# A change to a kernel

A Trainium2 kernel in Tile. Each change is traced through the code before it is run; then its result is given, and at the end why.

## The kernel

This version passes the check below. Parts that the changes do not touch are left out, as marked.

~~~python
from contextlib import ExitStack
import concourse.bass as bass
import concourse.tile as tile
from concourse import mybir
from concourse._compat import with_exitstack
F32 = mybir.dt.float32
BF = mybir.dt.bfloat16
I32 = mybir.dt.int32
AF = mybir.ActivationFunctionType
ALU = mybir.AluOpType
AX = mybir.AxisListType
PSUM = bass.MemoryType.PSUM
DRAM = bass.MemoryType.DRAM
HEADS = 8
# ... lines 15 to 20 left out
def general_path(ctx: ExitStack, tc: tile.TileContext, x, src, dst, edge_attr,
                              edge_weight, Wq, bq, Wk, bk, Wv, bv, Wo, bo, lam, out):
    nc = tc.nc
    N, F = x.shape
    E = src.shape[0]
    P = 128
    NH = -(-N // P)
    NREST = N - (NH - 1) * P
    NPART, NFIN = 14, 7
# ... lines 30 to 32 left out
    B = 4
# ... lines 34 to 40 left out
    consts = ctx.enter_context(tc.tile_pool(name="consts", bufs=1))
    dram = ctx.enter_context(tc.tile_pool(name="dram", bufs=1, space=DRAM))
    q_table = dram.tile([NH * P, F], F32, name="q_table")
# ... lines 44 to 52 left out
    nc.vector.tensor_scalar(ident_hi, ident, float(P), None, op0=ALU.mult)
# ... lines 54 to 57 left out
    slots = consts.tile([P, P], BF, name="slots")
    nc.gpsimd.iota(slots, pattern=[[1, P]], base=0, channel_multiplier=0,
                   allow_small_or_imprecise_dtypes=True)
# ... lines 61 to 72 left out
    for lo in range(0, NH, NPART):
        hi = min(lo + NPART, NH - 1)
# ... lines 75 to 87 left out
    with tc.tile_pool(name="wload", bufs=2) as wload, \
            tc.tile_pool(name="wps", bufs=2, space=PSUM) as wps:
        for w, to in ((Wq, wqv[:, 0, :]), (Wv, wqv[:, 1, :]), (Wk, wk), (Wo, wo)):
            w_in = wload.tile([P, F], F32, name="w_in")
            nc.sync.dma_start(w_in, w)
            w_ps = wps.tile([P, F], F32, name="w_ps")
            nc.tensor.transpose(w_ps, w_in, ident)
            nc.scalar.copy(to, w_ps)
    edges = tc.alloc_tile_pool(name="edges", bufs=1)
# ... lines 97 to 105 left out
    with tc.tile_pool(name="prep", bufs=1) as prep:
# ... lines 107 to 135 left out
    with tc.tile_pool(name="node", bufs=2) as node, \
            tc.tile_pool(name="node_ps", bufs=2, space=PSUM) as node_ps, \
            tc.tile_pool(name="hist", bufs=4) as hist, \
            tc.tile_pool(name="hist_ps", bufs=1, space=PSUM) as hist_ps:
        for lo in range(0, NH, NPART):
# ... lines 141 to 149 left out
            for i in range(NPART):
# ... lines 151 to 155 left out
                hT = node.tile([P, P], F32, name="hT", bufs=3)
# ... lines 157 to 176 left out
        before = hist.tile([P, 1], F32, name="before", bufs=1)
        nc.vector.tensor_copy(before, before_ps)
        nc.vector.tensor_scalar(end, upto, before, None, op0=ALU.add)
        nc.vector.tensor_sub(start, end, degree)
    def to_rows(pool, at, shape, name):
        p = shape[0]
        a = pool.tile([P] + shape[1:], I32, name=name + "_a")
        b = pool.tile([P] + shape[1:], I32, name=name + "_b")
        c = pool.tile([P] + shape[1:], I32, name=name + "_c")
        nc.vector.tensor_scalar(a[:p], at, P - 1, 4, op0=ALU.bitwise_and, op1=ALU.logical_shift_left)
        nc.vector.tensor_scalar(b[:p], at, 7, C - 1, op0=ALU.logical_shift_right, op1=ALU.bitwise_and)
        nc.vector.tensor_scalar(c[:p], at, 11, 11, op0=ALU.logical_shift_right,
                                op1=ALU.logical_shift_left)
        nc.vector.tensor_tensor(a[:p], a[:p], b[:p], op=ALU.bitwise_or)
        nc.vector.tensor_tensor(a[:p], a[:p], c[:p], op=ALU.bitwise_or)
        return a
    with tc.tile_pool(name="work", bufs=3) as work, \
            tc.tile_pool(name="tables", bufs=3) as tables, \
            tc.tile_pool(name="edge_ps", bufs=1, space=PSUM) as edge_ps:
        whole = edge_attr[:J * P, :].rearrange("(p j) f -> p j f", p=P)
        table = start
        for j, nb, p in groups:
            ea = work.tile([P, B, F], F32, name="ea", bufs=4)
# ... lines 200 to 203 left out
            qq = work.tile([P, B, 2, F], F32, name="qq", bufs=4)
# ... lines 205 to 225 left out
            at = work.tile([P, 2, B], F32, name="at")
# ... lines 227 to 230 left out
                same = work.tile([P, P], F32, name="same", bufs=2)
# ... lines 232 to 240 left out
            place = work.tile([P, B], I32, name="place")
            nc.vector.tensor_add(place[:p, :nb], at[:p, 0, :nb], at[:p, 1, :nb])
            row = to_rows(work, place[:p, :nb], [p, nb], "row")
            eT_ps = edge_ps.tile([P, B, P], F32, name="eT_ps", bufs=2)
# ... lines 245 to 248 left out
            k_ps = edge_ps.tile([P, B, F], F32, name="k_ps", bufs=2)
            nc.tensor.matmul(k_ps[:p, :nb, :], ones[:, :p], bk_row[:, :nb, :], start=True, stop=False)
            for b in range(nb):
                nc.tensor.matmul(k_ps[:p, b, :], eT[:, b, :p], wk, start=False, stop=(b == nb - 1))
            prod = work.tile([P, B, 3, F], F32, name="prod", bufs=2)
            nc.vector.tensor_mul(prod[:p, :nb, 0:2, :], qq[:p, :nb, :, :],
                                 k_ps[:p, :nb, None, :].to_broadcast([p, nb, 2, F]))
            nc.vector.tensor_mul(prod[:p, :nb, 2, :], qq[:p, :nb, 0, :], qq[:p, :nb, 1, :])
            line = work.tile([P, B, R], F32, name="line")
# ... lines 258 to 260 left out
            nc.scalar.copy(line[:p, :nb, ATT], att[:p, j:j + nb])
            nc.scalar.copy(line[:p, :nb, DST:],
                           dst_f[:p, j:j + nb, None].to_broadcast([p, nb, R - DST]))
            for b in range(nb):
                put = nc.gpsimd.indirect_dma_start(
                    out=ordered, out_offset=bass.IndirectOffsetOnAxis(ap=row[:p, b:b + 1], axis=0),
# ... lines 267 to 270 left out
    W = 512
    NB = W // P
    lists = ordered.rearrange("(g s e c) r -> s e g (c r)", g=4, s=NS, e=P)
    kept = states.rearrange("(g s e c) r -> s e g c r", g=4, s=NS, e=P)
    with tc.tile_pool(name="scan", bufs=2) as scan, \
            tc.tile_pool(name="scan_ps", bufs=2, space=PSUM) as scan_ps, \
            tc.tile_pool(name="back_ps", bufs=2, space=PSUM) as back_ps:
        last_d, last_m, last_den, last_num = None, None, None, None
        for s in range(NS):
            ls = scan.tile([P, 4, C, R], F32, name="ls", bufs=3)
            nc.sync.dma_start(ls.rearrange("p g c r -> p g (c r)"), lists[s])
            for c0 in range(0, C, NB):
# ... lines 283 to 302 left out
                else:
                    nc.scalar.copy(d[:, 0:1], last_d)
                    nc.scalar.copy(m[:, 0:1], last_m)
                nc.scalar.copy(d[:, 1:], d_ps)
# ... lines 307 to 330 left out
                for i, t in enumerate((m[:, 1:], den, num)):
# ... lines 332 to 335 left out
                    nc.scalar.copy(ts[:, :, :, i, :].rearrange("p g b r -> p b g r"), t_ps)
                nc.sync.dma_start(kept[s, :, :, c0:c0 + NB, :].rearrange("e g c r -> e g (c r)"),
                                  ts.rearrange("p g b i r -> p g (b i r)"))
    with tc.tile_pool(name="ends", bufs=1) as ends, \
            tc.tile_pool(name="fin", bufs=2) as fin, \
            tc.tile_pool(name="fin_ps", bufs=2, space=PSUM) as fin_ps:
# ... lines 342 to 344 left out
        some = ends.tile([P, NH], F32, name="some")
        nc.vector.tensor_scalar(some, degree, 0.0, None, op0=ALU.is_gt)
# ... lines 347 to 355 left out
        rows = to_rows(ends, spot, [P, 4, NH], "rows")
        for lo in range(0, NH, NFIN):
            st = fin.tile([P, NFIN, 4, 3 * R], F32, name="st", bufs=3)
            for i in range(NFIN):
                for g in range(4):
                    nc.gpsimd.indirect_dma_start(
                        out=st[:, i, g, :], out_offset=None, in_=states,
                        in_offset=bass.IndirectOffsetOnAxis(ap=rows[:, g, lo + i:lo + i + 1], axis=0))
# ... lines 364 to 399 left out
            for i in range(0, NFIN, B):
# ... lines 401 to 404 left out
                hT = fin.tile([P, B, P], F32, name="hT")
                nc.scalar.copy(hT[:, :nb], h_ps[:, :nb])
                o_ps = fin_ps.tile([P, B, F], F32, name="o_ps")
                nc.tensor.matmul(o_ps[:, :nb, :], ones, bo_row[:, :nb, :], start=True, stop=False)
                for b in range(nb):
                    nc.tensor.matmul(o_ps[:, b, :], hT[:, b, :], wo, start=False, stop=(b == nb - 1))
                o = fin.tile([P, B, F], F32, name="o")
                nc.scalar.copy(o[:, :nb], o_ps[:, :nb])
# ... lines 413 to 415 left out
            hi = min(lo + NFIN, NH - 1)
            nc.sync.dma_start(node_rows(out, lo, hi), y[:, :hi - lo, :])
# ... lines 418 to 420 left out
def ordered_path(ctx: ExitStack, tc: tile.TileContext, flag, x, src, dst, edge_attr, edge_weight,
                 Wq, bq, Wk, bk, Wv, bv, Wo, bo, lam, out):
    nc = tc.nc
    N, F = x.shape
    E = src.shape[0]
    P = 128
    NI = -(-N // P)
    NP = P * NI
    BE, JN = 512, 4
    NB = -(-E // BE)
    S = 5
    T = (NB + S - 1) // S
    G = T - 1
    RB = 4
    RW = NB // RB
    RC = RB * BE
    EL = E - (NB - 1) * BE
    assert S * G + 1 == NB and NB % RB == 0 and EL % JN == 0
    W = 42
    K3 = 3 * W
    H3 = 3 * HEADS
    R = S * H3
    HEAD = 64
    NU, CU = NI // 2, 7
# ... lines 445 to 454 left out
        of = parts_of(u)
        t = -(-(UN * (u + 1) + NEAR - START * of[0]) // RATE)
        return t + 2 if len(of) == 1 and t < T else None
    def first_use(g):
        lo, hi = g * JN * P, (g + 1) * JN * P
        return min((t for t in range(G) for s in range(S)
                    if START * s + RATE * t - NEAR < hi and START * s + RATE * t + NEAR + W > lo),
# ... lines 462 to 470 left out
    assert all((t - 2) * S + 2 > (2 * i + 2) * S for i, (t, g) in enumerate(in_loop))
    dram = ctx.enter_context(tc.tile_pool(name="dram", bufs=1, space=DRAM))
    q_table = dram.tile([NP, F], F32, name="q_table")
    q3_table = dram.tile([3 * NP, F], BF, name="q3_table")
    rel_d = dram.tile([NB, BE], BF, name="rel_d")
    FB = HEAD + BE
    far_d = dram.tile([(NB + 1) * FB], BF, name="far_d")
    sums = [dram.tile([NP, 2, 2 * H3], F32, name=f"sums{i}") for i in range(S)]
    pinned = {}
    def pin(inst):
        engine = str(inst.ins.engine)
        if engine in pinned:
            tc.add_manual_dep(inst.ins, pinned[engine], mybir.DependencyInfo(
                mybir.DependencyClass.NoSync, mybir.DependencyReason.DATA), reason="in order")
        pinned[engine] = inst.ins.name
        return inst
    consts = ctx.enter_context(tc.tile_pool(name="consts", bufs=1))
    jp = consts.tile([P, P], I32, name="jp")
    pin(nc.gpsimd.iota(jp, pattern=[[1, P]], base=0, channel_multiplier=-1))
    ident = consts.tile([P, P], F32, name="ident")
    pin(nc.vector.tensor_scalar(ident, jp, 0.0, None, op0=ALU.is_equal))
# ... lines 492 to 500 left out
    pin(nc.gpsimd.iota(threes, pattern=[[3, W]], base=0, channel_multiplier=-1,
                   allow_small_or_imprecise_dtypes=True))
    nc.vector.tensor_scalar(threes, threes, 0.0, None, op0=ALU.is_le)
    nc.vector.tensor_reduce(third, threes, AX.X, ALU.add)
    before = consts.tile([P, 1], F32, name="before")
# ... lines 506 to 519 left out
    blank = jp.bitcast(F32)[:, :2 * 2 * H3]
# ... lines 521 to 524 left out
    minus_b = consts.tile([P, P], BF, name="minus_b")
    nc.vector.tensor_scalar(minus_b, ident, -1.0, None, op0=ALU.mult)
    shows = consts.tile([K4, JN, S, W], BF, name="shows")
    ends_t = [consts.tile([K4, P], BF, name=f"ends_t{i}") for i in range(2)]
    for to in ends_t:
# ... lines 530 to 533 left out
    LOOK, QQ, RAW, SOON, DRAIN = 26, 28, 24, 3, 12
    FIRST, REST = 3, 5
    AHEAD, IDX, EDGES = LOOK + FIRST, 8, 5
    ends_ab = consts.tile([P, REST * JN, 2, 2 * H3], F32, name="ends_ab")
    spare = ends_ab.rearrange("p n i c -> p (n i c)")
    firsts = spare[:, :FIRST * JN * F].rearrange("p (g j f) -> g p j f", g=FIRST, j=JN)
    base_f = spare[0:1, :T * S].rearrange("o (t s) -> o t s", s=S)
# ... lines 541 to 543 left out
    gath = edges.enter_context(tc.tile_pool(name="gath", bufs=QQ))
    load = edges.enter_context(tc.tile_pool(name="load", bufs=2))
    sources = {}
    def load_sources(t, of=slice(0, S)):
# ... lines 548 to 559 left out
        lo = t if t < G else t - 1
        return lo, slice(0, S * G) if t < G else slice(1, S * G + 1)
    def fetch(t):
        if t >= T:
            return
        at, part = block_rows(t)
        relb = None
        if t < G:
            relb = load.tile([K3, S, BE], BF, name="relb")
            pin(nc.sync.dma_start(relb, rel_d[part].rearrange("(s b) e -> s b e", b=G)
                                  [None, :, at, :].to_broadcast([K3, S, BE])))
        if t % 2 == 0:
# ... lines 572 to 574 left out
            of = bass.AP(far_d.tensor, far_d.offset + lo, [[G * FB, S], [0, H3], [1, n * FB]])
            pin(nc.sync.dma_start(fars[t // 2][:, :n].rearrange("r b f -> r (b f)"), of))
        far = fars[t // 2][:, t % 2]
        to = [mybir.EngineType.SP] if t < G - 1 else [mybir.EngineType.SP, mybir.EngineType.Activation]
# ... lines 579 to 585 left out
    def fetch_rows(t, of=range(S)):
        if t >= G:
            return
        if 0 in of:
            st[t]["win"] = load.tile([K3, S, F], BF, name="win")
        for s in of:
            pin(nc.sync.dma_start(st[t]["win"][:, s, :],
                                  q3_table[bass.ds(base_v[t][s] * 3, K3), :]))
    def fetch_edges(g):
        if g < end and g % S in EA:
            n = EA[g % S]
            ea = load.tile([P, n, JN * F], F32, name=f"ea_{n}", bufs=1)
            for i in range(n):
                eas[g + i] = ea[:, i]
            pin(nc.sync.dma_start(
                ea, edge_attr[:end * BE, :].rearrange("(s b p j) f -> p s b (j f)", s=S, b=G, p=P)
                [:, g % S:g % S + n, g // S, :]))
    ohs = {}
    def one_hots(g):
        if g < end:
            oh = ohs[g] = load.tile([K3, BE], BF, name="oh", bufs=5)
            d = st[g // S]["relb"][:, g % S, :]
            pin(nc.scalar.activation(d, d, AF.Abs, bias=before[:K3]))
            pin(nc.scalar.activation(oh, d, AF.Relu, bias=1.0, scale=-1.0))
    raw = {k: consts.tile([P, RAW, JN], F32, name=f"raw_{k}") for k in ("inv", "shift")}
    def gather(g, held=None):
        if g < end:
            qq = qqs[g] = firsts[g] if g < FIRST else gath.tile([P, JN, F], F32, name="qq")
            for j in range(JN):
                rows = pin(nc.gpsimd.indirect_dma_start(
                    out=qq[:, j, :], out_offset=None, in_=x if g < RAW else q_table,
# ... lines 617 to 619 left out
                if held is not None:
                    tc.add_manual_dep(rows.ins, held, mybir.DependencyInfo(
# ... lines 622 to 633 left out
        at = s * G * BE
# ... lines 635 to 637 left out
        n = min(T, (E - at) // BE)
        pin(nc.sync.dma_start(tops[:, :n, s:s + 1],
                              dst[None, at + BE - 1:at + (n - 1) * BE + BE:BE, None]))
    few = {}
    def fetch_few():
        few["i"] = consts.tile([2 * EL, 1], I32, name="few_i")
# ... lines 644 to 658 stand in the diff
        to = to.rearrange("p (u k) f -> p u (k f)", k=2)
        full = min(lo + n, NU - 1) - lo
        if full < n:
            pin(nc.gpsimd.memset(to[96:, full:, :], 0.0))
            pin(q.dma_start(to[:LAST, full, :],
                            x[(NU - 1) * 2 * P:, :].rearrange("(p k) f -> p (k f)", k=2)))
        pin(q.dma_start(to[:, :full, :], units(x, lo, full, F)))
    now = {}
# ... lines 667 to 677 left out
        pin(nc.scalar.activation(of, sq, AF.Sqrt, bias=eps, scale=1.0 / F))
# ... lines 679 to 682 left out
    with tc.tile_pool(name="prep", bufs=1) as prep, \
            tc.tile_pool(name="node", bufs=2) as node, \
            tc.tile_pool(name="prep_ps", bufs=2, space=PSUM) as prep_ps, \
            tc.tile_pool(name="node_ps", bufs=3, space=PSUM) as node_ps:
# ... lines 687 to 702 left out
        def load_x(of):
            for g, n in of:
                n = len(range(g * JN, min(NI, (g + n) * JN)))
                nodes_in(xq[:, g * JN:g * JN + n, :], g * 2, n // 2, nc.sync)
        load_x(runs[:1])
        load_sources(0, slice(1, S))
        pin(nc.sync.dma_start(w_in[:, 0, :], Wq))
        load_x(runs[1:2])
        load_x(runs[2:8])
        load_sources(1)
        load_x(runs[8:])
# ... lines 714 to 736 left out
        def turn_edges(of, to, which=range(RB)):
# ... lines 738 to 747 left out
            return prep.tile([P, RC], BF, name="of", tag="of")[:RW]
        due = places.bitcast(F32)
        pin(nc.gpsimd.iota(due, pattern=[[RATE, T], [START, S]], base=0, channel_multiplier=0,
                           allow_small_or_imprecise_dtypes=True))
        def near_due():
            offset = prep.tile([1, T, S], F32, name="offset", tag="terms")
# ... lines 754 to 759 left out
        def cast_dst():
            pin(nc.scalar.copy(dst_f, dst_r))
# ... lines 762 to 782 left out
        def store_far():
            rows = far_d[:NB * FB].rearrange("(r a e) -> r a e", a=RB, e=FB)
            pin(nc.sync.dma_start(rows[:, :, HEAD:], got["cuts"].rearrange("r (a e) -> r a e", a=RB)))
            pin(nc.sync.dma_start(rows[:, :, :HEAD], got["heads"]))
# ... lines 787 to 789 left out
        def turn_w(i, to):
            w_ps = prep_ps.tile([P, F], F32, name="t_ps")
            pin(nc.tensor.transpose(w_ps, w_in[:, i, :], ident))
            pin(nc.scalar.copy(to, w_ps))
# ... lines 794 to 812 left out
        def turn_h(p):
            n = len(tiles_of(p))
            h_ps = node_ps.tile([P, JN, P], F32, name="h_ps")
            for b, i in enumerate(tiles_of(p)):
                pin(nc.tensor.transpose(h_ps[:, b, :], xq[:, i, :], ident))
            hT = hTs[p] = node.tile([P, JN, P], F32, name="hT", bufs=2)
            pin(nc.scalar.copy(hT[:, :n], h_ps[:, :n]))
        def nodes_q(p):
            n, g = len(tiles_of(p)), order[p]
            q_ps = node_ps.tile([P, JN, F], F32, name="q_ps")
# ... lines 823 to 827 left out
            pin(nc.sync.dma_start(units(q_table, g * 2, n // 2, F),
                                  q.rearrange("p (u k) f -> p u (k f)", k=2)))
            del hTs[p]
# ... lines 831 to 833 left out
        def term_1(i):
            q3s[i] = node.tile([P, JN, 3, F], BF, name="q3", bufs=2)
            pin(nc.scalar.copy(q3s[i][:, :, 0, :], q_of(i)))
        def term_2(i):
            rest = rests[i] = prep_ps.tile([P, JN, F], F32, name="t_ps")
            pin(nc.tensor.matmul(rest, ident, q_of(i), start=True, stop=False))
            pin(nc.tensor.matmul(rest, minus_b, q3s[i][:, :, 0, :], start=False, stop=True))
            pin(nc.scalar.copy(q3s[i][:, :, 1, :], rest))
        def term_3(i):
            q3 = q3s.pop(i)
            pin(nc.vector.tensor_sub(q3[:, :, 2, :], rests.pop(i), q3[:, :, 1, :]))
# ... lines 845 to 848 left out
        raw["hT"], raw["q"] = {}, {}
        def raw_measure(lo, hi, g):
            if g == lo:
                now["stats"] = node.tile([P, 4 * JN, 6], F32, name="raw_stats", bufs=1)
            for j in range(JN):
                pin(nc.vector.bn_stats(now["stats"][:, (g - lo) * JN + j, :], qqs[g][:, j, :]))
            if g == hi - 1:
                n = (hi - lo) * JN
                of, by = [raw[k][:, lo:hi, :].rearrange("p g j -> p (g j)") for k in ("inv", "shift")]
                now["sum"] = sum_up(node, now["stats"][:, :n], n, of, by)
        def raw_root():
            now["root"] = root_of(*now.pop("sum"))
        def raw_invert():
            invert(*now.pop("root"))
        def raw_turn(g):
            h_ps = node_ps.tile([P, JN, P], F32, name="h_ps")
            for j in range(JN):
                pin(nc.tensor.transpose(h_ps[:, j, :], qqs[g][:, j, :], ident))
            hT = raw["hT"][g] = node.tile([P, JN, P], F32, name="hT", bufs=2)
            pin(nc.scalar.copy(hT, h_ps))
        def raw_product(g):
            q_ps = raw["q"][g] = node_ps.tile([P, JN, F], F32, name="q_ps")
            for j in range(JN):
                pin(nc.tensor.matmul(q_ps[:, j, :], raw["hT"][g][:, j, :], wq, start=(j == 0),
                                     stop=(j == JN - 1)))
        def raw_add(g):
            pin(nc.vector.tensor_add(qqs[g], raw["q"].pop(g), bq_all[:, None, :].to_broadcast([P, JN, F])))
# ... lines 876 to 881 left out
        def beside(turn, *of):
            side.setdefault(turn, []).append(of)
# ... lines 884 to 892 left out
        for lo, turn in ((0, 7), (4, 11), (8, 15), (12, 20)):
            for g in range(lo, lo + 4):
                beside(turn + g - lo, raw_measure, lo, lo + 4, g)
            beside(turn + 4, raw_root)
            beside(turn + 5, raw_invert)
# ... lines 898 to 902 left out
        def aside(turn):
            for of in side.pop(turn, []):
# ... lines 905 to 910 left out
        def measure(n):
            for at in range(done[0], min(done[0] + n, NI)):
                lo, hi = parts[0]
                if at == lo:
                    now["tiles"] = node.tile([P, 20, 6], F32, name="stats", bufs=1)
                pin(nc.vector.bn_stats(now["tiles"][:, at - lo, :], row_of(at)))
                if at == hi - 1:
                    measured.append(sum_up(node, now["tiles"][:, :hi - lo], hi - lo, inv[:, lo:hi], shift[:, lo:hi]))
                    parts.pop(0)
                done[0] = at + 1
        def settle():
            while rooted:
                invert(*rooted.pop(0))
        def ready():
            while measured:
                rooted.append(root_of(*measured.pop(0)))
        measure(8)
        ready()
        for g in range(-2, GN):
# ... lines 930 to 940 left out
            for of in range(RAW):
                turn = (5 * of - 30) // 4
                if max(turn, -2) == g:
                    gather(of, pinned[str(mybir.EngineType.PE)] if g >= 0 else None)
            aside(g)
            if g == 9:
# ... lines 947 to 953 stand in the diff
    fin = ctx.enter_context(tc.tile_pool(name="fin", bufs=2))
    def unit_in(to, u):
        to = to.rearrange("p k f -> p (k f)")
        if u < NU - 1:
            pin(nc.sync.dma_start(to, units(x, u, 1, F)[:, 0, :]))
        else:
# ... lines 960 to 964 left out
    def scores_of(ab, score):
        den, num = ab[:, :, 0, 0:H3], ab[:, :, 0, H3:]
# ... lines 967 to 970 left out
    class Nodes:
        def __init__(self, of):
            self.of = of
            self.n = 2 * len(of)
            self.h = self.hT = None
        def load_x(self, to=None):
            self.x = fin.tile([P, JN, F], F32, name="x_in", bufs=5) if to is None else to
            for i, u in enumerate(self.of):
                unit_in(self.x[:, 2 * i:2 * i + 2, :], u)
        def load_sums(self, to=None, more=None):
            self.ab = fin.tile([P, JN, 2, 2 * H3], F32, name="ab", bufs=3) if to is None else to
# ... lines 982 to 986 left out
        def load_last(self, to, q, which):
            of = [u for u in self.of if len(parts_of(u)) > which]
            if of:
                s, i = parts_of(of[0])[which], self.of.index(of[0])
                assert all(parts_of(u)[which] == s for u in of) and of == self.of[i:i + len(of)]
# ... lines 992 to 995 left out
        def normalize(self, lo, hi):
            if lo == 0 and self.h is None:
                self.h = fin.tile([P, JN, F], F32, name="h", bufs=4)
            for b in range(lo, min(hi, self.n)):
                n = column(2 * self.of[b // 2] + b % 2)
                pin(nc.scalar.activation(self.h[:, b, :], self.x[:, b, :], AF.Relu,
                                         bias=shift[:, n:n + 1], scale=inv[:, n:n + 1]))
        def scores(self):
            n = self.n
# ... lines 1005 to 1016 stand in the diff
            if bias is not None:
                self.begin_product(to, bias)
            for b in range(self.n):
                pin(nc.tensor.matmul(to[:, b, :], self.hT[:, b, :], w, start=False,
                                     stop=(b == self.n - 1)))
        def project_v(self, to):
            self.held = to
            self.product(to, bv3, wv)
        def keep_v(self, to):
            self.product(to, bv3, wv)
            self.held = self.h[:, :self.n]
            pin(nc.scalar.copy(self.held, to[:, :self.n]))
# ... lines 1029 to 1034 left out
        def project_o(self, to, begun=False):
            n = self.n
            self.product(to, None if begun else bo3, wo)
            o = self.h[:, :n]
            self.held = to
            pin(nc.scalar.activation(o, to[:, :n], AF.Copy, scale=SLOPE))
# ... lines 1041 to 1054 left out
    pairs, todo = {}, sorted((stored_at(u), u) for u in range(NU) if stored_at(u) is not None)
    for t in range(0, T - 1, 2):
        if len(todo) > 1 and todo[1][0] <= t:
            pairs[t] = Nodes([todo.pop(0)[1], todo.pop(0)[1]])
    rest, left = [], sorted([u for _, u in todo] + [u for u in range(NU) if stored_at(u) is None])
    while left:
        n = 2 if len(left) > 1 and left[1] == left[0] + 1 else 1
        rest.append(Nodes(left[:n]))
        left = left[n:]
    rest.sort(key=lambda of: -of.n)
    with tc.tile_pool(name="work", bufs=2) as work, \
            tc.tile_pool(name="scan", bufs=2) as scan, \
            tc.tile_pool(name="ps", bufs=1, space=PSUM) as ps:
        ks, eTs, qds, q_ps, lTs = {}, {}, {}, {}, {}
        def turn(g):
            eT_ps = ps.tile([P, JN, P], F32, name="eT_ps", bufs=1)
            for j in range(JN):
                pin(nc.tensor.transpose(eT_ps[:, j, :], eas[g][:, j * F:(j + 1) * F], ident))
            eT = work.tile([P, JN, P], F32, name="eT", bufs=3)
            pin(nc.scalar.copy(eT, eT_ps))
            eTs[g] = eT
        def project(g):
            k_ps = ks[g] = ps.tile([P, JN, F], F32, name="k_ps", bufs=2)
            for j in range(JN):
                pin(nc.tensor.matmul(k_ps[:, j, :], eTs[g][:, j, :], wk, start=(j == 0), stop=False))
            pin(nc.tensor.matmul(k_ps, ones3, bk3, start=False, stop=True))
            del eTs[g]
        def spread_q(g):
            s, d = g % S, st[g // S]
            qd_ps = q_ps[g] = ps.tile([P, JN, F], F32, name="qd_ps", bufs=2)
            for j in range(JN):
                pin(nc.tensor.matmul(qd_ps[:, j, :], ohs[g][:, j * P:(j + 1) * P],
# ... lines 1087 to 1093 stand in the diff
                lTs[t] = scan.tile([P, JN, S, H3], F32, name="lT", bufs=4)
            prod = work.tile([P, JN, 3, F], F32, name="prod", bufs=1)
            pin(nc.vector.tensor_mul(prod[:, :, 0, :], qqs[g], ks[g]))
            pin(nc.vector.tensor_mul(prod[:, :, 1, :], qqs[g], q_ps[g]))
            pin(nc.vector.tensor_mul(prod[:, :, 2, :], qds[g], ks[g]))
            pin(nc.vector.tensor_reduce(lTs[t][:, :, s, :],
                                        prod.rearrange("p j i (h d) -> p j (i h) d", d=DIM), AX.X,
                                        ALU.add))
            del ks[g], q_ps[g], qds[g], qqs[g]
        last = {}
        assert len(rest) <= REST
# ... lines 1105 to 1112 left out
        def small(shape, name):
            return ps.tile(shape, F32, name=name, tag="small", bufs=3)
        l_end = scan.tile([R, HEAD], F32, name="l_end", bufs=1)
        nc.vector.memset(l_end, 0.0)
        def turn_logits(t):
            l_ps = small([R, P, JN], "l_ps")
# ... lines 1119 to 1122 left out
        def turn_head(t):
            n = HEAD // JN
            h_ps = small([R, n, JN], "h_ps")
# ... lines 1126 to 1129 left out
            if t == 0:
                l_few = scan.tile([R, HEAD], F32, name="l_few", bufs=1)
                pin(nc.scalar.copy(l_few, st[t]["l_head"]))
                pin(nc.sync.dma_start(l_end[:R - H3, :], l_few[H3:, :]))
        def logits_few():
            eT_ps = small([P, EL], "few_ps")
            pin(nc.tensor.transpose(eT_ps, few["ea"], ident[:EL, :EL]))
            eT = scan.tile([P, EL], F32, name="few_eT", bufs=1)
            pin(nc.scalar.copy(eT, eT_ps))
            k_ps = small([EL, F], "few_ps")
            pin(nc.tensor.matmul(k_ps, ones3[:, :EL], b3[:, 1, :], start=True, stop=False))
            pin(nc.tensor.matmul(k_ps, eT, wk, start=False, stop=True))
            prod = work.tile([P, JN, 3, F], F32, name="prod", bufs=1)[:EL, 0]
            for i in range(2):
                pin(nc.vector.tensor_mul(prod[:, 2 * i, :], few["q"][:, i, :], k_ps))
            pin(nc.vector.tensor_mul(prod[:, 1, :], few["q"][:, 0, :], few["q"][:, 1, :]))
            l = scan.tile([EL, H3], F32, name="few_l", bufs=1)
            pin(nc.vector.tensor_reduce(l, prod.rearrange("p i (h d) -> p (i h) d", d=DIM), AX.X,
                                        ALU.add))
            l_ps = small([H3, EL], "few_ps")
            pin(nc.tensor.transpose(l_ps, l, ident[:EL, :EL]))
            lT = scan.tile([H3, EL], F32, name="few_lT", bufs=1)
            pin(nc.scalar.copy(lT, l_ps))
            pin(nc.sync.dma_start(l_end[R - H3:, :EL], lT))
        def scan_here(t):
# ... lines 1155 to 1159 left out
            pin(nc.scalar.copy(last["u"], u[:, BE - 1:]))
# ... lines 1161 to 1165 left out
        def scan_on(t):
            d = st[t]
            n = BE if t < G else HEAD
            u = gath.tile([P, JN, F], F32, name="qq")[:R].rearrange("r j f -> r (j f)")
# ... lines 1170 to 1189 left out
        def turn_max(t):
            d = st[t]
            if t == G:
                d["mT"] = small([HEAD, R], "m_ps")
                pin(nc.tensor.transpose(d["mT"], d["m"], ident[:R, :R]))
                return
            m_ps = d["mT"] = small([P, JN, R], "m_ps")
            for j in range(JN):
                pin(nc.tensor.transpose(m_ps[:, j, :], d["m"][:, j::JN], ident[:R, :R]))
        def powers(t):
            d = st[t]
            if t < G:
                mT = d["mT"].rearrange("p j (s c) -> p j s c", s=S)
                back = work.tile([P, JN, S, 2, H3], F32, name="back")
# ... lines 1204 to 1208 left out
                del lTs[t]
            else:
                back = fin.tile([P, JN, F], F32, name="x_in", bufs=5).rearrange("p j f -> p (j f)")
                back = back[:HEAD, :S * 2 * H3].rearrange("p (s i c) -> p s i c", s=S, i=2)
# ... lines 1213 to 1215 left out
        def weigh_powers(t):
            back = st[t]["weigh"]
            if t == G:
                pin(nc.vector.tensor_mul(back[:, :, 1, :], back[:, :, 0, :],
                                         att_g[:, :, None].to_broadcast([HEAD, S, H3])))
                return
            at, part = block_rows(t)
            att = st[t].get("att", att_t[:, part, :].rearrange("p (s b) j -> p j s b", b=G)[:, :, :, at:at + 1])
            pin(nc.vector.tensor_mul(back[:, :, :, 1, :], back[:, :, :, 0, :],
                                     att.to_broadcast([P, JN, S, H3])))
# ... lines 1226 to 1232 left out
        def show_ends(t):
            sel = st[t]["sel"] = work.tile([P, JN, S, W], F32, name="sel", bufs=3)
            if t == G:
                of = sel[:HEAD, 0]
                d = small([HEAD, S, W], "d_ps")
                pin(nc.tensor.matmul(d.rearrange("p s w -> p (s w)"), ends_t[3],
                                     shows_g.rearrange("k s w -> k (s w)"), start=True, stop=True))
                pin(nc.scalar.activation(of, d, AF.Abs))
                pin(nc.scalar.activation(of, of, AF.Relu, bias=1.0, scale=-1.0))
                return
            for i in range(0, JN, 2):
                bank = small([P, JN * F], "d_ps")
                d = bank[:, :2 * S * W].rearrange("p (j s w) -> p j s w", j=2, s=S)
                pin(nc.tensor.matmul(bank[:, :2 * S * W], ends_t[t % 2 if t < G - 1 else 2],
                                     shows[:, i:i + 2].rearrange("k j s w -> k (j s w)"),
                                     start=True, stop=True))
                if i and t < G - 3:
                    at, part = block_rows(t)
                    att = bank[:, 2 * S * W:2 * S * W + JN * S].rearrange("p (j s) -> p j s", j=JN)
                    st[t]["att"] = att[:, :, :, None]
                    pin(nc.tensor.matmul(att, ident, att_t[:, part, :].rearrange("p (s b) j -> p j s b", b=G)
# ... lines 1254 to 1276 stand in the diff
                                         d["back"][j][:n, s].rearrange("p i c -> p (i c)"),
                                         start=(s == 0 and j == 0), stop=(s == S - 1 and j == js - 1)))
            pin(copy(rows[:W, :S], w_ps))
            d["rows"] = [rows[:W, s, :] for s in range(S)]
        def put_rows(t, of=range(S), q=nc.sync):
            for s in of:
                first = 1 if t == 0 and s > 0 else 0
                upto = 1 if t == T - 1 and s < S - 1 else W
                pin(q.dma_start(
                    sums[s][first:NP][bass.ds(base_v[t][s], upto - first), t % 2, :],
                    st[t]["rows"][s][first:upto, :]))
            if S - 1 in of:
                del st[t], base_v[t]
        def later(f, t, *more):
            if 0 <= t < T:
                f(t, *more)
        def nodes_before(t, s):
            new, old = pairs.get(t - t % 2), pairs.get(t - t % 2 - 2)
            if new and t % 2 == 1 and s == 4:
                new.project_v(small([P, JN, F], "node_ps"))
            if t == G - 1 and s == 4:
                new.keep_v(small([P, JN, F], "node_ps"))
            if old and t % 2 == 0 and s == 4:
                old.project_o(small([P, JN, F], "node_ps"))
        def nodes_between(t, s):
            new, old = pairs.get(t - t % 2), pairs.get(t - t % 2 - 2)
            even = t % 2 == 0
            if new and even and s == 0:
                new.load_x()
            if new and even and s == 2:
                new.normalize(0, 2 if t < G - 1 else 4)
            if new and even and s == 3:
                new.load_sums()
                if t < G - 1:
                    new.normalize(2, 4)
                else:
                    new.turn(small([P, JN, P], "node_ps"))
            if new and not even and s == 0:
                new.scores()
            if new and not even and s == 1:
                new.turn(small([P, JN, P], "node_ps"))
            if new and not even and s == 4:
                new.weigh(new.held)
            if old and even and s == (1 if t < T else 2):
                old.turn(small([P, JN, P], "node_ps"))
            if old and even and s == 4:
# ... lines 1323 to 1326 left out
        assert len(rest) <= len(starts)
        late, turned = {}, {2: (0, 1), 5: (2, 3), 7: (4,)}
        def halves(n=2):
            return [gath.tile([P, JN, F], F32, name="qq") for _ in range(n)]
        def begin_rest(at):
            if at in turned:
                late.update(zip(turned[at], halves(len(turned[at]))))
            for r, (of, begin) in enumerate(zip(rest, starts)):
                if at == begin:
                    to, of.h = halves()
                    of.load_x(to)
                if at == begin + 2:
                    of.normalize(0, 4)
                if at == begin + 3:
                    of.hT = late[r]
                    of.turn(small([P, JN, P], "node_ps"))
                if at == begin + 4:
                    of.keep_v(small([P, JN, F], "node_ps"))
            if at == 6:
                for of in rest:
                    of.more = None
                    two = [i for i, u in enumerate(of.of) if len(parts_of(u)) > 1]
                    if two:
                        of.both = slice(2 * two[0], 2 * two[-1] + 2)
                        more = gath.tile([P, JN, F], F32, name="qq").rearrange("p j f -> p (j f)")
                        of.more = more[:, :of.n * 4 * H3].rearrange(
# ... lines 1353 to 1355 left out
        def load_q(g):
            n = min(JN, NI - g * JN)
            of = parts_q[g] = work.tile([P, JN, F], F32, name="q_in", bufs=1)[:, :n]
            pin(nc.sync.dma_start(of.rearrange("p (u k) f -> p u (k f)", k=2),
                                  units(q_table, g * 2, n // 2, F)))
        def first_term(g):
            of = parts_q[g]
            n = of.shape[1]
            q3 = work.tile([P, JN, 3, F], BF, name="q3", bufs=1)[:, :n]
            pin(nc.scalar.copy(q3[:, :, 0, :], of))
            parts_q[g] = of, q3
        def other_terms(g):
            of, q3 = parts_q[g]
            n = of.shape[1]
            rest = small([P, JN, F], "rest_ps")[:, :n]
            parts_q[g] = of, q3, rest
            pin(nc.tensor.matmul(rest, ident, of, start=True, stop=False))
            pin(nc.tensor.matmul(rest, minus_b, q3[:, :, 0, :], start=False, stop=True))
            pin(nc.scalar.copy(q3[:, :, 1, :], rest))
        def third_term(g):
            of, q3, rest = parts_q[g]
            pin(nc.vector.tensor_sub(q3[:, :, 2, :], rest, q3[:, :, 1, :]))
        def put_terms(g):
            of, q3, rest = parts_q.pop(g)
# ... lines 1380 to 1384 left out
        def terms_between(t, s):
# ... lines 1386 to 1391 left out
            elif t % 2 == 1 and s == 1:
                first_term(g)
            elif t % 2 == 1 and s == 2:
                other_terms(g)
            elif t % 2 == 1 and s == 3:
                third_term(g)
            elif t % 2 == 1 and s == 4:
                put_terms(g)
        raw_hT, raw_q = {}, {}
        def raw_last(g):
# ... lines 1402 to 1404 left out
            if k == 0:
                now["stats"] = scan.tile([P, 4 * JN, 6], F32, name="raw_stats", bufs=1)
            if k < 4:
                for j in range(JN):
                    pin(nc.vector.bn_stats(now["stats"][:, k * JN + j, :], qqs[lo + k][:, j, :]))
            elif k == 4:
                of, by = [raw[i][:, lo:lo + 4, :].rearrange("p g j -> p (g j)") for i in ("inv", "shift")]
                now["root"] = root_of(*sum_up(scan, now["stats"], 4 * JN, of, by, bufs=1))
            else:
                invert(*now.pop("root"))
        def raw_turn(g):
            if SOON <= g < RAW:
                h_ps = small([P, JN, P], "node_ps")
                for j in range(JN):
                    pin(nc.tensor.transpose(h_ps[:, j, :], qqs[g][:, j, :], ident))
                raw_hT[g] = fin.tile([P, JN, P], F32, name="hT")
                pin(nc.scalar.copy(raw_hT[g], h_ps))
        def raw_product(g):
            if SOON <= g < RAW:
                q_ps = raw_q[g] = small([P, JN, F], "node_ps")
# ... lines 1425 to 1427 left out
                del raw_hT[g]
        def raw_add(g):
            if SOON <= g < RAW:
                pin(nc.vector.tensor_add(qqs[g], raw_q.pop(g),
# ... lines 1432 to 1441 left out
        def sorted_in():
            bad_ps = small([1, P], "bad_ps")
# ... lines 1444 to 1457 left out
        tests = [
# ... lines 1459 to 1470 left out
        turn(0)
        project(0)
        spread_q(0)
        turn(1)
        raw_rectify(SOON)
        for g in range(end):
# ... lines 1477 to 1479 left out
            if g >= FIRST:
# ... lines 1481 to 1483 left out
            if g + 2 < end:
                turn(g + 2)
# ... lines 1486 to 1491 left out
            logits(g)
            if s == 0:
                later(turn_head, t - 1)
                later(scan_here, t - 2)
                if t > 1:
                    scan_head(t - 1)
# ... lines 1498 to 1506 stand in the diff
                later(powers, t - 2)
                fetch(t + 2)
                if t == G - 1:
                    turn_logits(t - 1)
                    scan_on(t - 1)
            elif s == 3:
                later(show_ends, t - 2)
                if t < G - 1:
                    later(weigh_powers, t - 2)
            elif t < G - 1:
                later(to_rows, t - 2)
# ... lines 1518 to 1527 stand in the diff
                later(put_rows, t - 3, [0, 1] if s == 0 else [s + 1])
            if t == G - 1:
                if s < 3:
                    select(G - 2 + s)
                if s == 2:
                    show_ends(G - 2)
                elif s == 4:
                    show_ends(G - 1)
# ... lines 1536 to 1541 left out
                raw_rectify(g + SOON + 1)
            if g < end - 1:
                nodes_between(t, s)
            terms_between(t, s)
            if 0 < g <= S + 1:
                load_bounds(g - 1)
            if s == 4 and 10 <= t < 10 + JN:
# ... lines 1549 to 1556 stand in the diff
                pin(nc.scalar.dma_start(
                    sums[g][of[0] * UN:(of[0] + len(of)) * UN].rearrange(
# ... lines 1559 to 1578 stand in the diff
        last_pair.weigh(last_pair.held)
        to_rows(G - 2)
        put_rows(G - 2)
        to_rows(G)
        put_rows(G, q=nc.scalar)
        to_rows(G - 1, nc.vector.tensor_copy)
        put_rows(G - 1, range(3))
        put_rows(G - 1, range(3, S), nc.scalar)
# ... lines 1587 to 1593 stand in the diff
        leaving.store(nc.scalar)
        last_pair.add_x(nc.vector)
        last_pair.store(nc.scalar)
# ... lines 1597 to 1602 stand in the diff
        score = scan.tile([P, len(rest) * JN, HEADS], F32, name="end_score", bufs=1)
        def join(r, engine):
            ab, more = ends_ab[:, r * JN:r * JN + rest[r].n], rest[r].more
            halves_of(ab, engine)
            if more is not None:
                to = ab[:, rest[r].both, 0, :]
                pin(engine.tensor_add(to, to, more[:, rest[r].both, 0, :]))
        def begin_end(r):
            of = rest[r]
            if r < 2:
                join(r, nc.vector)
            of.score = score[:, r * JN:(r + 1) * JN]
            scores_of(ends_ab[:, r * JN:r * JN + of.n], of.score[:, :of.n])
            of.weigh(of.held)
            of.turn(small([P, JN, P], "node_ps"))
        def leave(r, q=nc.sync):
            rest[r].add_x(nc.gpsimd if r < 2 else nc.vector)
            rest[r].store(q)
# ... lines 1621 to 1631 stand in the diff
        rest[-1].project_o(places_o[-1], begun=True)
        leave(len(rest) - 2, nc.scalar)
        leave(len(rest) - 1)
@with_exitstack
def kernel_body(ctx: ExitStack, tc: tile.TileContext, x, src, dst, edge_attr,
                              edge_weight, Wq, bq, Wk, bk, Wv, bv, Wo, bo, lam, out):
# ... lines 1638 to 1668 left out
~~~

## The check

Each version is built for the chip and then run in the instruction-level simulator with its race detector on. The run must end, and the outputs must be finite and agree with the reference within bounds. A version can fail by a data race, a semaphore race, a deadlock, NaN or inf, wrong values, a read of memory that it has not written, or a refusal by the build. The simulator fills memory that was never written with NaN and refuses most reads of bytes that still belong to an earlier tile. Tile gives a tile its slot at its first write; tiles of one tag take their slots in the order in which the code first writes them, while other ready work may be reordered; a deadlock over slots is found when the kernel is built. The race detector takes semaphore waits and drains, with what follows from them, as order. Queue order serves between TensorE's matmuls and transposes, except in the row-tile case below; on another engine it does not order a compute instruction's write after an earlier compute instruction's read, whatever the distance. It also counts as data races, when nothing orders them, two engines on one PSUM bank and 32-partition quadrant, reads included; two matmuls from different row tiles of one tiling mode into one bank and quadrant; and two Pool instructions in which different Q7 cores both read or both write the same 16 partitions, the cores being counted from each operand's start partition. A wait on an engine's compute instruction covers its earlier compute instructions. Most reads of SBUF or PSUM bytes last written under another tensor's name are refused, padding included.

## Change 1, to the kernel above

~~~diff
--- before.py
+++ after.py
@@ -644,15 +644,14 @@
         for i, t in enumerate((src, dst)):
             pin(nc.sync.dma_start(few["i"][i * EL:(i + 1) * EL, :], t[end * BE:, None]))
     def gather_few():
-        rows = gath.tile([P, JN, F], F32, name="qq")[:2 * EL]
-        few["q"], few["ea"] = rows[:EL, 0:2, :], rows[:EL, 2, :]
+        tiles = spare[:2 * EL, FIRST * JN * F:FIRST * JN * F + 3 * F].rearrange("p (i f) -> p i f", i=3)
+        few["all"], few["q"], few["ea"] = tiles, tiles[:EL, 0:2, :], tiles[:EL, 2, :]
         pin(nc.sync.dma_start(few["ea"], edge_attr[end * BE:, :]))
         pin(nc.gpsimd.indirect_dma_start(
-            out=rows[:, 0, :], out_offset=None, in_=q_table,
+            out=tiles[:, 0, :], out_offset=None, in_=q_table,
             in_offset=bass.IndirectOffsetOnAxis(ap=few["i"], axis=0)))
-        return rows
-    def part_few(rows):
-        pin(nc.sync.dma_start(rows[:EL, 1, :], rows[EL:, 0, :]))
+    def part_few():
+        pin(nc.sync.dma_start(few["q"][:, 1, :], few["all"][EL:, 0, :]))
     def units(t, lo, n, c):
         return t[lo * 2 * P:(lo + n) * 2 * P, :].rearrange("(u p k) c -> p u (k c)", p=P, k=2)
     def nodes_in(to, lo, n, q):
@@ -947,7 +946,7 @@
                 fetch_few()
         for g in range(RAW, AHEAD):
             gather(g)
-        rows_few = gather_few()
+        gather_few()
         for turn in range(GN, GN + 2):
             aside(turn)
         assert not side
@@ -1005,12 +1004,12 @@
             score = self.score = fin.tile([P, JN, HEADS], F32, name="score")
             halves_of(self.ab[:, :n], nc.vector)
             scores_of(self.ab[:, :n], score[:, :n])
-        def turn(self, to):
+        def turn(self, to, copy=nc.scalar.copy):
             for b in range(self.n):
                 pin(nc.tensor.transpose(to[:, b, :], self.h[:, b, :], ident))
             if self.hT is None:
                 self.hT = fin.tile([P, JN, P], F32, name="hT")
-            pin(nc.scalar.copy(self.hT[:, :self.n], to[:, :self.n]))
+            pin(copy(self.hT[:, :self.n], to[:, :self.n]))
         def begin_product(self, to, bias):
             pin(nc.tensor.matmul(to[:, :self.n, :], ones3, bias[:, :self.n, :], start=True, stop=False))
         def product(self, to, bias, w):
@@ -1087,7 +1086,7 @@
                                      d["win"][:, s, :], start=(j == 0), stop=(j == JN - 1)))
             qds[g] = work.tile([P, JN, F], F32, name="qd")
             pin(nc.scalar.copy(qds[g], qd_ps))
-            del ohs[g]
+            now["oh"] = ohs.pop(g)
         def logits(g):
             s, t = g % S, g // S
             if s == 0:
@@ -1254,23 +1253,27 @@
                                          [:, :, :, at], start=True, stop=True))
                 pin(nc.scalar.activation(sel[:, i:i + 2], d, AF.Abs))
             pin(nc.scalar.activation(sel, sel, AF.Relu, bias=1.0, scale=-1.0))
-        def to_rows(t, copy=nc.scalar.copy):
+        def to_rows(t, copy=nc.scalar.copy, of=((0, 3), (3, S))):
             d = st[t]
             n, js = (P, JN) if t < G else (HEAD, 1)
-            rows = work.tile([P, S, 2 * H3], F32, name="rows", bufs=3)
             if t < G - 2:
-                w_ps = small([3 * W, S, 2 * H3], "w_ps")
-                for lo, hi in ((0, 3), (3, S)):
+                if of[0][0] == 0:
+                    d["place"] = work.tile([P, S, 2 * H3], F32, name="rows", bufs=3), \
+                        small([3 * W, S, 2 * H3], "w_ps")
+                rows, w_ps = d["place"]
+                for lo, hi in of:
                     for j in range(JN):
                         pin(nc.tensor.matmul(w_ps[:(hi - lo) * W, lo:hi].rearrange("p s c -> p (s c)"),
                                              d["sel"][:n, j, lo:hi, :].rearrange("p s w -> p (s w)"),
                                              d["back"][j][:n, lo:hi].rearrange("p s i c -> p (s i c)"),
                                              start=(j == 0), stop=(j == JN - 1)))
-                for lo, hi in ((0, 3), (3, S)):
+                for lo, hi in of:
                     pin(nc.scalar.copy(rows[:(hi - lo) * W, lo:hi], w_ps[:(hi - lo) * W, lo:hi]))
                 d["rows"] = [rows[s % 3 * W:(s % 3 + 1) * W, s, :] for s in range(S)]
                 return
-            w_ps = small([W, S, 2 * H3], "w_ps")
+            rows = work.tile([P, S, 2 * H3], F32, name="rows", bufs=3)
+            w_ps = ps.tile([P, JN, F], F32, name="qd_ps" if t == G else "k_ps", bufs=2)
+            w_ps = w_ps.rearrange("p j f -> p (j f)")[:W, :S * 2 * H3].rearrange("p (s c) -> p s c", s=S)
             for s in range(S):
                 for j in range(js):
                     pin(nc.tensor.matmul(w_ps[:, s, :], d["sel"][:n, j, s, :],
@@ -1498,9 +1501,9 @@
                 later(select, t - 2)
             elif s == 1:
                 later(scan_back, t - 2)
-                if t == 3:
-                    part_few(rows_few)
-                elif t == 4:
+                if t == 12:
+                    part_few()
+                elif t == 24:
                     logits_few()
             elif s == 2:
                 later(turn_max, t - 2)
@@ -1518,10 +1521,8 @@
                 later(turn_logits, t - 1)
             else:
                 turn_logits(G - 1)
-                pairs[G - 1].keep_v(small([P, JN, F], "node_ps"))
                 weigh_powers(G - 3)
                 scan_on(G - 1)
-                to_rows(G - 3)
             ahead, k = (t + 2, s - 3) if s > 2 else (t + 1, s + 2)
             fetch_rows(ahead, [k])
             if s < S - 1:
@@ -1549,8 +1550,8 @@
                 load_att(t - 10)
             if g == 7:
                 show()
-            elif 0 <= g - 21 < len(tests):
-                tests[g - 21]()
+            elif 0 <= g - 131 < len(tests):
+                tests[g - 131]()
             begin_rest(g - (end - DRAIN))
             if g < S:
                 of = [u for u in range(NU) if g in parts_of(u)]
@@ -1559,20 +1560,29 @@
                         "(n p) i c -> p n (i c)", p=P),
                     blank[:, None, :].to_broadcast([P, 2 * len(of), 2 * 2 * H3])))
         leaving, last_pair = pairs[G - 3], pairs[G - 1]
-        put_rows(G - 3)
+        unused = ps.tile([P, JN, F], F32, name="eT_ps", bufs=1)
+        def keep_on(n):
+            for _ in range(n):
+                pin(nc.tensor.matmul(unused.rearrange("p j f -> p (j f)"), minus_b[:K3, :], now["oh"],
+                                     start=True, stop=True))
         scan_head(G - 1, st[G - 1]["l"][:, :HEAD])
+        last_pair.keep_v(ps.tile([P, JN, F], F32, name="qd_ps", bufs=2))
+        show_ends(G)
         scan_back(G - 2)
         turn_max(G - 2)
-        show_ends(G)
+        to_rows(G - 3, of=((0, 3),))
         scan_on(G)
         scan_back(G - 1)
         powers(G - 2)
         scan_back(G)
+        keep_on(2)
         turn_max(G - 1)
         turn_max(G)
-        weigh_powers(G - 2)
         powers(G)
         powers(G - 1)
+        to_rows(G - 3, of=((3, S),))
+        put_rows(G - 3)
+        weigh_powers(G - 2)
         weigh_powers(G)
         weigh_powers(G - 1)
         last_pair.scores()
@@ -1587,7 +1597,7 @@
         for of in rest:
             if of.more is not None:
                 halves_of(of.more[:, of.both], nc.gpsimd)
-        last_pair.turn(small([P, JN, P], "node_ps"))
+        last_pair.turn(small([P, JN, P], "node_ps"), nc.vector.tensor_copy)
         leaving.project_o(small([P, JN, F], "node_ps"))
         last_pair.project_o(small([P, JN, F], "node_ps"))
         leaving.add_x(nc.vector)
@@ -1597,6 +1607,7 @@
         places_o = [ps.tile([P, JN, F], F32, name="eT_ps", bufs=1)]
         for r in range(2):
             places_o += [ps.tile([P, JN, F], F32, name=name, bufs=2) for name in ("k_ps", "qd_ps")]
+        keep_on(8)
         for r, of in enumerate(rest):
             of.load_last(ends_ab[:, r * JN:r * JN + of.n], nc.sync, 0)
             of.begin_product(places_o[r], bo3)
@@ -1621,11 +1632,12 @@
         for r in range(2, len(rest)):
             join(r, nc.gpsimd)
         begin_end(0)
-        for r in range(1, len(rest) - 1):
+        rest[0].project_o(places_o[0], begun=True)
+        begin_end(1)
+        for r in range(2, len(rest) - 1):
             begin_end(r)
             rest[r - 1].project_o(places_o[r - 1], begun=True)
-            if r > 1:
-                leave(r - 2)
+            leave(r - 2)
         rest[-2].project_o(places_o[-2], begun=True)
         begin_end(len(rest) - 1)
         leave(len(rest) - 3)
~~~

### Trace

1. Inventory.
- `gather_few`/`part_few`: the few rows move from a `gath` "qq" slot to `spare` columns `FIRST*JN*F` onward.
- Prep end: `gather_few()` has its result in `few`.
- `Nodes.turn`: copy engine selectable.
- `spread_q`: last one-hot kept in `now["oh"]`.
- `to_rows`: may run in two halves holding `d["place"]`; for t >= G-2 it uses "k_ps"/"qd_ps" instead of "small".
- Loop: `part_few` at t=12, `logits_few` at t=24; `keep_v` and `to_rows(G - 3)` leave the last turn; tests start at g=131.
- Tail: new `unused` bank under "eT_ps", `keep_on`, `show_ends(G)` earlier, `to_rows(G - 3)` split round the scans, `weigh_powers(G-2)` later.
- End: `last_pair.turn` copies on VectorE; `keep_on(8)`; rest loop reordered.

2. Few rows. `ends_ab` holds REST*JN*2*2*H3 = 5*4*2*48 = 1920 floats per partition. With F=128, `FIRST*JN*F` = 1536, and 1536+384 = 1920, so the slice ends exactly at the tile's end. `firsts` occupies 0..1535, disjoint. Does the second row set have a writer? The gather writes `tiles[:, 0, :]` on 2*EL partitions, `part_few` moves the upper EL to index 1, and the DMA of `edge_attr` fills index 2. All three are written under the `ends_ab` tensor before `logits_few` reads them. The printed rest-node uses of `ends_ab` sit from `begin_rest(g - (end - DRAIN))` onward. Lines 541 to 543 are left out, so other early users of `spare` cannot be judged. One fewer "qq" tile only loosens that tag.

3. Tests at 131. Each takes one turn, so all must finish before `end`. The list and its inputs are left out, and so is E; nothing printed shows a loss.

4. `keep_on`. Operands are `minus_b[:K3, :]` (126 by 128, bf16) and `now["oh"]` (126 by 512, bf16), output 512 fp32 columns, one bank. Is the one-hot still held? It is the last "oh" tile allocated, so no later tile takes its slot. `unused` is first written at `keep_on(2)`; `places_o[0]`, same tag with one buffer, is first written by `begin_product` after `keep_on(8)`. The slot passes on at that first write, after every access to `unused`. No cycle there.

5. `keep_v` in the tail. It reads `hT`, filled at t=G-1, s=3, and writes `h` before `weigh`. Its "qd_ps" tile needs one of two slots, whose earlier tiles were consumed by `logits`. This is sound.

6. `show_ends(G)` against the "sel" slots. The line is `sel = st[t]["sel"] = work.tile([P, JN, S, W], F32, name="sel", bufs=3)`. First writes in the last turn t=G-1:
- s=2: `show_ends(G - 2)`.
- s=3: `later(show_ends, t - 2)`, which is G-3.
- s=4: `show_ends(G - 1)`.
That is three tiles. Which have been read out when `show_ends(G)` runs? Sel(G-2) is read by `to_rows(G - 2)`, far down the tail; sel(G-1) later still. Sel(G-3) was read by `to_rows(G - 3)` in the loop before the change. Now that call is gone, and its second half `to_rows(G - 3, of=((3, S),))` stands after `powers(G - 1)`. So the first write to sel(G), `pin(nc.scalar.activation(of, d, AF.Abs))`, has to wait for the (3,S) matmuls of G-3. A wait on later code is not itself fatal, since PE may go ahead; whether PE can reach those matmuls has to be followed.

7. PE order. Every instruction here is pinned, so PE runs: keep_v product, `show_ends(G)` matmul, `turn_max(G-2)`, `to_rows` (0,3), `keep_on(2)`, `turn_max(G-1)`, `turn_max(G)`, then the (3,S) matmuls. The "small" tag has `bufs=3`. Tiles in order:
- d_ps(G): written by PE; its only reader is the Abs of step 6, so it stays held until sel(G) has a slot.
- m_ps(G-2): held until `powers(G-2)` reads it.
- w_ps(G-3): held until the (3,S) copy, because `d["place"]` keeps it for both halves.
- m_ps(G-1): can take the slot of m_ps(G-2) once `powers(G-2)` has run.
- m_ps(G): needs a fourth place, so one of d_ps(G), w_ps(G-3) or m_ps(G-1) must be released.

8. Can any of the three be released?
d_ps(G) needs Abs, which needs the sel slot, which needs the (3,S) matmuls, which are pinned behind `turn_max(G)`. w_ps(G-3) needs those same matmuls. m_ps(G-1) is read by `powers(G-1)`. That function's lines 1204 to 1208 are left out, but its target is `back = work.tile([P, JN, S, 2, H3], F32, name="back")` in a pool of `bufs=2`. Back(G-3) is still wanted by (3,S), back(G-2) is wanted by `to_rows(G-2)`, so back(G-1) waits for (3,S) as well. All three releases lead back to the (3,S) matmuls, and those stand behind `turn_max(G)`, which waits for a release. The circle closes.

9. Does the old tail meet this? There `to_rows(G - 3)` precedes `show_ends(G)` on PE, so sel(G-3), back(G-3) and w_ps are all freed before the tail, and the Abs gets its slot. The count of three "sel" buffers agrees with the passing code. ScalarE being blocked at the Abs also holds up the (0,3) copy and any later activation, which only tightens the cycle.

10. Remaining places. `to_rows(G-2)`, `(G)`, `(G-1)` view a bank of 512 floats as 5*48 = 240 columns; fine. `places_o` takes "k_ps" and "qd_ps" after those copies. VectorE may read PSUM in `last_pair.turn`. `rest[0].project_o` before `begin_end(1)` uses its own hT from `late`.

11. Weighing. The slot cycle over "sel", "small" and "back" depends on printed buffer counts and pinned order, not on timing, so it is met on every schedule when the kernel is built. Nothing earlier in the build is seen to fail. The forecast is a deadlock over slots; the residual doubt is the unprinted body of `powers`.

Verdict before the run: it deadlocks (chance of passing: 6 in 100).

### Result

The version deadlocked.

~~~text
DeadlockException: Deadlock detected!
Tile sel_26485 (needed by I-26488, InstActivation from kernel.py::1239) is waiting for a slot of tag 'sel' (without tag= or offset=, a tile's tag is its name) of pool 'work' (bufs=3); all of that tag's slots are held by sel_26394, sel_26429, sel_26466.
Tile m_ps_26522 (needed by I-26523, InstMatmult from kernel.py::1193) is waiting for a slot of tag 'small' of pool 'ps' (bufs=3); all of that tag's slots are held by d_ps_26486, m_ps_26517, w_ps_26498.
Tile back_26526 (needed by I-26527, InstTensorTensor from kernel.py::1205) is waiting for a slot of tag 'back' (without tag= or offset=, a tile's tag is its name) of pool 'work' (bufs=2); all of that tag's slots are held by back_26382, back_26510.
If the tiles on a line above must be live at the same time, raise bufs= for their tag or give some of them another tag.
  line 1676, in kernel: with _tile.TileContext(nc) as tc:
~~~

## Trying a fix

Steps 6 to 8 found this circle. `sel_26485` is the tile of `show_ends(G)`, `m_ps_26522` that of `turn_max(G)`, and `back_26526` that of `powers(G - 1)`; `w_ps_26498` belongs to the split `to_rows(G - 3)`. A separate place for the small G selection frees `d_ps_26486` and keeps the new order.

~~~diff
--- before.py
+++ after.py
@@ -1231,6 +1231,7 @@
                 pin(nc.sync.dma_start(ends_t[t % 2 if t < G - 1 else 2][1:, :], of))
         def show_ends(t):
-            sel = st[t]["sel"] = work.tile([P, JN, S, W], F32, name="sel", bufs=3)
             if t == G:
+                sel = work.tile([P, JN, 3, F], F32, name="prod", bufs=1).rearrange("p j i f -> p j (i f)")
+                sel = st[t]["sel"] = sel[:, 0:1, :S * W].rearrange("p j (s w) -> p j s w", s=S)
                 of = sel[:HEAD, 0]
                 d = small([HEAD, S, W], "d_ps")
@@ -1240,4 +1241,5 @@
                 pin(nc.scalar.activation(of, of, AF.Relu, bias=1.0, scale=-1.0))
                 return
+            sel = st[t]["sel"] = work.tile([P, JN, S, W], F32, name="sel", bufs=3)
             for i in range(0, JN, 2):
                 bank = small([P, JN * F], "d_ps")
~~~

The "prod" slot is free after the last `logits`, and 210 of its 384 columns suffice, so no space is added. The Abs then releases d_ps(G); w_ps(G-3), m_ps(G-1) and m_ps(G) fill the three "small" places. The (3,S) matmuls run and release back(G-3) for `powers(G - 1)`. The risks are a left-out user of "prod" in the tail, and faults in the moved few rows or late tests that the deadlock hid. Chance of passing: 79 in 100.

The patched version passed the check.

The run confirms that the circle is gone and that the values agree in the simulator; the patched version was not run on a chip. It cures the fault: sel(G) no longer needs the slot of sel(G-3), and the split `to_rows(G - 3)` keeps its place. The `Abs` waits for the last `logits` to finish with "prod". That no left-out tail line disturbs "prod" was a guess.

## Why change 1 failed

The deciding rule comes from the code and the message: `pin` fixes each engine's order, and a slot is freed only after its tile's last access. A tile whose first write that access waits for, directly or through other tiles and engines, must therefore find a slot elsewhere. In the passing kernel the whole `to_rows(G - 3)` stood in the last turn, before the tail's `show_ends(G)`, so its tiles were released in time.

On a chip. The build stops while the instructions are being ordered, so no program exists and nothing reaches a chip.

The trace in hindsight. Steps 6 to 8 decided it, and they hold. Step 8 leaned on the left-out body of `powers`; the message settles that doubt, since it shows `powers(G - 1)` waiting for a "back" slot. Steps 2 and 3 rested on left-out lines about early uses of `spare` and the length of `tests`. The failing build says nothing of them. The patched version passes with those changes in place, which clears them in the simulator.

To carry over. When a pinned consumer is split or moved later, list for each tag it frees the tiles first written in between. Then check that the engine's pinned order reaches the consumer before any instruction that has to wait, directly or through other tiles and engines, for one of those slots.
